# A change to a kernel

A Trainium2 kernel in raw Bass. Each change is traced through the code before it is run; then its result is given, and at the end why.

## The inputs

From the reference program:

~~~python
kernel_name = 'mk_metaformer_d4_conv_nchw256_r4_1cf09a'
~~~

The reference program's inputs, by name, type and shape:

~~~text
x: float32 [16, 64, 16, 16]
L0_conv_conv_up_w: float32 [32, 64, 3, 3]
L0_conv_conv_up_b: float32 [32]
L0_conv_centroids: float32 [32, 64]
L0_conv_upfc_w: float32 [64, 2048]
L0_conv_upfc_b: float32 [64]
L0_conv_t1_w: float32 [64, 128, 1, 1]
L0_conv_t1_b: float32 [64]
L0_conv_t2_w: float32 [64, 64, 1, 1]
L0_conv_t2_b: float32 [64]
L0_ffn_attention_mask: float32 [8, 1, 1, 1024]
L0_ffn_wr: float32 [64, 1]
L0_ffn_br: float32 [1]
L0_ffn_w1: float32 [64, 256]
L0_ffn_b1: float32 [256]
L0_ffn_w2: float32 [256, 64]
L0_ffn_b2: float32 [64]
L1_conv_w1: float32 [32, 64]
L1_conv_w2: float32 [64, 32]
L1_conv_w_enc: float32 [1, 64]
L1_conv_b_enc: float32 [1]
L1_ffn_gate_w: float32 [64, 16]
L1_ffn_gate_b: float32 [16]
L1_ffn_w1: float32 [16, 64, 128]
L1_ffn_w2: float32 [16, 64, 128]
L1_ffn_w3: float32 [16, 128, 64]
L2_conv_wq: float32 [128, 64]
L2_conv_wdw: float32 [64, 1, 3, 3]
L2_conv_wpw: float32 [256, 64]
L2_conv_wout: float32 [64, 128]
L2_conv_bout: float32 [64]
L2_ffn_Wr: float32 [64, 8]
L2_ffn_br: float32 [8]
L2_ffn_ln_g: float32 [8, 64]
L2_ffn_ln_b: float32 [8, 64]
L2_ffn_W1: float32 [8, 64, 256]
L2_ffn_b1: float32 [8, 256]
L2_ffn_W2: float32 [8, 256, 64]
L2_ffn_b2: float32 [8, 64]
L3_conv_w: float32 [64, 64, 3, 3]
L3_ffn_Wr: float32 [64, 8]
L3_ffn_br: float32 [8]
L3_ffn_W1: float32 [8, 64, 128]
L3_ffn_b1: float32 [8, 128]
L3_ffn_W2: float32 [8, 128, 64]
L3_ffn_b2: float32 [8, 64]
L3_ffn_gamma: float32 [64]
L3_ffn_beta: float32 [64]
~~~

## The kernel

This version passes the check below. Parts that the changes do not touch are left out, as marked.

~~~python
from contextlib import ExitStack, contextmanager
import concourse.bass as bass
from concourse import mybir
F32 = mybir.dt.float32
F32R = mybir.dt.float32r
I32 = mybir.dt.int32
ALU = mybir.AluOpType
ACT = mybir.ActivationFunctionType
X_AXIS = mybir.AxisListType.X
P = 128
B, C, H, W = 16, 64, 16, 16
PIX = H * W
TOK = B * PIX
NT = TOK // P
G = 4
TG = NT // G
BG = B // G
QG = BG // 2
CHUNK = 512
NCHUNK = TOK // CHUNK
PADW = W + 2
# ... lines 22 to 26 left out
E2, H2 = 8, 256
E3, H3 = 8, 128
HEADS, DH = 8, 16
INNER = HEADS * DH
def build(nc, a, out):
    ctx = ExitStack()
    with ctx:
# ... lines 34 to 45 left out
        def sb(name, shape, dt=F32, region="all"):
            size = 4
            for d in shape[1:]:
                size *= d
            at = BASE[region] + used[region]
            used[region] += (size + 31) // 32 * 32
            assert used[region] <= SIZE[region], (name, region, used[region])
            place[name] = at
            return nc.alloc_sbuf_tensor_at(name, shape, dt, offset=at)
# ... lines 55 to 64 left out
        def signals(*counts):
            made = {}
            for total, names in counts:
                for name in names.split():
                    handle, base = free.pop(0) if free else (sem(name), 0)
                    made[name] = Signal(handle, base)
                    made[name].total = total
                    made[name].lead = 0
            return made
        def retire(made):
            free.extend((x.sem, x.base + x.total) for name, x in made.items() if name[0] != "x")
        ps = ctx.enter_context(nc.psum_tensor("ps", [P, 8, 512], F32))
        ident = sb("ident", [P, P])
        ones = sb("ones", [P, P])
        neghalf = sb("neghalf", [P, NT])
        eps_c = sb("eps_c", [P, 4])
        band = sb("band", [P, 4])
        X = sb("X", [P, NT, C])
        XIN = sb("XIN", [P, B // 2, PIX])
        U = sb("U", [P, NT, C])
        Y = XIN[:, :, :].rearrange("p q s -> p (q s)").rearrange("p (t c) -> p t c", c=C)
        tok_tmp = [sb(f"tok_tmp{i}", [P, TG, C]) for i in range(2)]
        tok_split = [sb(f"tok_split{i}", [P, TG, 2, C], F32R) for i in range(2)]
        tokT = sb("tokT", [P, TOK], F32R)
        ST = sb("ST", [P, NT, 6])
        mean2x = sb("mean2x", [P, NT])
# ... lines 91 to 93 left out
        var = sb("var", [P, NT])
        vpe = sb("vpe", [P, NT])
        rstd = sb("rstd", [P, NT])
        nmean = sb("nmean", [P, NT])
        nmr = sb("nmr", [P, NT])
        n2 = sb("n2", [P, NT])
        n2b = sb("n2b", [P, NT])
        n2c = sb("n2c", [P, NT])
        rn = sb("rn", [P, NT])
# ... lines 103 to 178 left out
        r8 = [sb(f"r8{i}", [P, NT], region="mid") for i in range(8)]
# ... lines 180 to 192 left out
        wq_raw = sb("wq_raw", [INNER, C])
        wq_t = sb("wq_t", [P, INNER], region="mid")
        wq = sb("wq", [P, 2, INNER], F32R)
        wkv_raw = sb("wkv_raw", [INNER, 2, C])
        wkv = sb("wkv", [P, 2, INNER], region="mid")
        wo_raw = sb("wo_raw", [C, INNER])
        wo = sb("wo", [INNER, C], region="mid")
        b_o = sb("b_o", [P, C])
# ... lines 201 to 207 left out
        q_exp_buf = sb("q_exp_buf", [P, TG, INNER], region="late")
        qr = [sb(f"qr{i}", [P, TG * HEADS], region="late") for i in range(3)]
        q_T = sb("q_T", [INNER, TOK], region="late")
        kv_in = [sb(f"kv_in{i}", [P, CHUNK], region="late") for i in range(2)]
        k_exp = hid_buf[0:2]
        k_tok = [sb(f"k_tok{i}", [P, 4, INNER], region="late") for i in range(2)]
        v_tok = [sb(f"v_tok{i}", [P, 4, INNER], region="late") for i in range(2)]
        nkm = sb("nkm", [P, B], region="mid")
        ksum = sb("ksum", [P, B], region="mid")
        rks = sb("rks", [P, B], region="mid")
        CTX = sb("CTX", [INNER, B, INNER], region="late")
# ... lines 219 to 225 stand in the diff
        lnb = sb("lnb", [C, E2])
        b1_raw = sb("b1_raw", [2 * E2, P])
        b1_6 = sb("b1_6", [P, 2 * E2])
        b1_t = sb("b1_t", [P, 2 * E2])
        b2_6 = sb("b2_6", [P, E2 // 2])
        w1_raw = sb("w1_raw", [P, E2, H2], region="mid")
# ... lines 232 to 243 left out
        conv_copy = [sb(f"conv_copy{i}", [P, CHUNK], region="last") for i in range(2)]
# ... lines 245 to 255 left out
        im = [sb(f"im{i}", [B, E3], region="last") for i in range(8)]
        i1 = [sb(f"i1_{i}", [B, 1], region="last") for i in range(4)]
# ... lines 258 to 269 left out
        w1_pick = [sb(f"w1_pick{i}", [P, 2, H3], F32R, region="last") for i in range(8)]
        w2_pick = [sb(f"w2_pick{i}", [P, C], region="last") for i in range(8)]
        gelu_buf = [hid_buf[i // 2][:, (i % 2) * PIX:(i % 2 + 1) * PIX] for i in range(8)]
        sum_copy = [sb(f"sum_copy{i}", [P, PIX], region="last") for i in range(2)]
# ... lines 274 to 294 left out
        vlink, plink = vchain.link, pchain.link
        def bc(ap, n):
            return ap.unsqueeze(2).to_broadcast([ap.shape[0], ap.shape[1], n])
        def bcm(ap, n):
            return ap.unsqueeze(1).to_broadcast([ap.shape[0], n, ap.shape[1]])
# ... lines 300 to 307 left out
        def wwait(eng, key):
            eng.wait_ge(w_loaded[key][0], w_loaded[key][1])
# ... lines 310 to 337 left out
        s_cu, s_t, s_fc = [[sem(f"w_{part}_{step}") for step in ("ps", "copied", "split")] for part in ("cu", "t", "fc")]
# ... lines 339 to 367 left out
        def w0_scalar(act):
            act.wait_ge(s_cu[0], 1)
            src = ps[0:C, 0, 0:9 * K0].rearrange("p (t k) -> p t k", k=K0)
# ... lines 371 to 378 left out
            act.activation(centT[:, :], ps[0:C, 1, 3 * C:3 * C + K0], ACT.Copy).then_inc(s_t[1], 1)
        def fc_scalar(act):
            act.wait_ge(s_fc[0], 1)
            act.activation(fcT[:, :, :].rearrange("p j c -> p (j c)"), ps[:, 2:4, :].rearrange("p a b -> p (a b)"),
                           ACT.Copy).then_inc(s_fc[1], 1)
# ... lines 384 to 395 left out
        def ln_stats(dve, g, src, ready):
            t0, t1_ = g * TG, (g + 1) * TG
            for t in range(TG):
                last = dve.bn_stats(ST[:, t0 + t, :], src[:, t, :])
            vlink(last)
            st = ST[:, t0:t1_, :]
            dve.tensor_tensor(mean2x[:, t0:t1_], st[:, :, 1], st[:, :, 4], ALU.add)
            dve.tensor_tensor(mean_diff[:, t0:t1_], st[:, :, 1], st[:, :, 4], ALU.subtract)
            vlink(dve.tensor_tensor(m2_sum[:, t0:t1_], st[:, :, 2], st[:, :, 5], ALU.add))
            vlink(dve.scalar_tensor_tensor(m2_between[:, t0:t1_], mean_diff[:, t0:t1_], 0.25, mean_diff[:, t0:t1_], ALU.mult, ALU.mult))
            dve.scalar_tensor_tensor(var[:, t0:t1_], m2_sum[:, t0:t1_], 1.0 / C, m2_between[:, t0:t1_], ALU.mult,
                                     ALU.add).then_inc(ready.sem, 1)
        def ln_stats_of(dve, g, x_sem, var_sem, per=1):
            dve.wait_ge(*x_sem(per * (g + 1)))
            ln_stats(dve, g, X[:, g * TG:(g + 1) * TG, :], var_sem)
            dve.wait_ge(*var_sem(g + 1))
        def ln_rstd(pool, g, eps, ready, done):
            t0, t1_ = g * TG, (g + 1) * TG
            pool.wait_ge(*ready(g + 1))
            pool.tensor_tensor(nmean[:, t0:t1_], mean2x[:, t0:t1_], neghalf[:, t0:t1_], ALU.mult)
# ... lines 416 to 421 stand in the diff
                tt = g * TG + t
                last = act.activation(U[:, tt, :] if dst is None else dst[:, t, :], src[:, tt, :], ACT.Identity,
                                      bias=nmr[:, tt:tt + 1], scale=rstd[:, tt:tt + 1])
            last.then_inc(u_sem.sem, 1)
        STEPS = 6
        STEPS_AT = {9: (0,), 10: (1,), 11: (2, 3, 4), 13: (5,)}
        def chunk_stats(dve, i, src, ready, step):
# ... lines 429 to 438 left out
            else:
                vlink(dve.scalar_tensor_tensor(m2_between[:, sl], mean_diff[:, sl], 0.25, mean_diff[:, sl], ALU.mult, ALU.mult))
                dve.scalar_tensor_tensor(var[:, sl], m2_sum[:, sl], 1.0 / C, m2_between[:, sl], ALU.mult, ALU.add).then_inc(ready.sem, 1)
        def chunk_rstd(pool, i, eps, ready, done):
            sl = slice(4 * i, 4 * i + 4)
            pool.wait_ge(*ready(i + 1))
# ... lines 445 to 447 left out
            pool.tensor_tensor(nmr[:, sl], nmean[:, sl], rstd[:, sl], ALU.mult).then_inc(done.sem, 1)
        def chunk_norm(act, i, rstd_sem, u_sem, src=X, dst=U):
            act.wait_ge(*rstd_sem(i + 1))
# ... lines 451 to 453 left out
            last.then_inc(u_sem.sem, 1)
        def chunk_splits(dve, u_sem, fs_sem, ps_sem, groups):
            for g in groups:
                dve.wait_ge(*u_sem(2 * g + 2))
                if g >= 2:
                    dve.wait_ge(*ps_sem(2 * (g - 1)))
                split(dve, tok_split[g % 2], U[:, g * TG:(g + 1) * TG, :], fs_sem)
        def ln_norm_vector(dve, g, rstd_sem, u_sem, src=X, dst=None, by_dve=TG // 2):
            if by_dve:
                dve.wait_ge(*rstd_sem(g + 1))
            for t in range(by_dve):
                tt = g * TG + t
                last = dve.tensor_scalar(U[:, tt, :] if dst is None else dst[:, t, :], src[:, tt, :], rstd[:, tt:tt + 1],
                                         nmr[:, tt:tt + 1], ALU.mult, ALU.add)
            if by_dve:
                vlink(last)
            dve.wait_ge(*u_sem(g + 1))
        def ln_center(dve, g, src, dst):
            return dve.scalar_tensor_tensor(dst, bc(mean2x[:, g * TG:(g + 1) * TG], C), -0.5, src, ALU.mult, ALU.add)
        def split(dve, us, u, ready):
            vlink(dve.tensor_copy(us[:, :, 0, :], u))
            dve.tensor_tensor(us[:, :, 1, :], u, us[:, :, 0, :].bitcast(F32), ALU.subtract).then_inc(ready.sem, 1)
# ... lines 476 to 481 left out
        def to_padded(act, bank, xp, qi, done, extra_wait=None):
            v = ps[:, bank, :].rearrange("p (h r y x) -> p h r y x", h=2, r=2, x=W)
            for half in range(2):
                dst = xp[:, 2 * qi:2 * qi + 2, :].rearrange("p r (y x) -> p r y x", x=PADW)
# ... lines 486 to 501 left out
        def c0_vector(dve):
            dve.memset(b_cu[K0:C, :], 0.0).then_inc(s["consts"], 1)
            dve.wait_ge(s["consts"], NCONST)
            def stats(g):
                dve.wait_ge(s["xt_done"], g + 1)
                src = X[:, g * TG:(g + 1) * TG, :]
                ln_stats(dve, g, src, m["c0_var"])
            def norm(g):
                sl = slice(g * TG, (g + 1) * TG)
                src = X[:, sl, :]
# ... lines 512 to 631 left out
        def u_vector(dve):
            e0, e1, e2 = [x[:, :, :] for x in clus]
# ... lines 634 to 738 left out
        def t_vector(dve):
            wwait(dve, "b_t2")
            def hs(j):
# ... lines 742 to 744 left out
            def fin(g):
# ... lines 746 to 749 left out
                dve.tensor_tensor(mlp_out[g % 2][:, :, :], ps[:, 4 + g % 2, :].rearrange("p (t c) -> p t c", c=C),
                                  bcm(b_t2[:, :], TG), ALU.add).then_inc(m["t_o"].sem, 1)
# ... lines 752 to 775 left out
        def ln_pool(pool, eps, var_sem, rstd_sem):
            for g in range(G):
                ln_rstd(pool, g, eps, var_sem, rstd_sem)
        def ln_vector(dve, rstd_sem, u_sem, fs_sem, ps_sem, extra=None, by_dve=TG // 2):
            for g in range(G):
                sl = slice(g * TG, (g + 1) * TG)
                ln_norm_vector(dve, g, rstd_sem, u_sem, by_dve=by_dve)
                if g >= 2:
                    dve.wait_ge(*ps_sem(2 * (g - 1)))
# ... lines 785 to 791 stand in the diff
                    pe.wait_ge(*ft_sem(2 * g))
                else:
# ... lines 794 to 808 stand in the diff
                if g == 0:
                    for sem_, v in first_wait:
                        act.wait_ge(*sem_(v))
                for j in (2 * g, 2 * g + 1):
                    act.wait_ge(*ps_sem(j + 1))
                    if sums is None:
                        act.activation(tokT[:, j * CHUNK:(j + 1) * CHUNK], ps[:, j % 2, :], ACT.Copy).then_inc(ft_sem.sem, 1)
                        continue
                    for r in range(2):
                        src, dst = [x.rearrange("p (h r s) -> p r h s", h=2, r=2)[:, r, :, :]
                                    for x in (ps[:, j % 2, :], tokT[:, j * CHUNK:(j + 1) * CHUNK])]
                        last = act.activation(dst, src, ACT.Copy, accum_out=sums[:, 2 * j + r:2 * j + r + 1])
                    last.then_inc(ft_sem.sem, 1)
        def f_pool(pool):
            ln_pool(pool, 1e-5, m["f_var"], m["f_rstd"])
            for g in range(G):
                sl = slice(g * TG, (g + 1) * TG)
                pool.wait_ge(*m["f_fs"](g + 1))
                pool.tensor_tensor(X[:, sl, :], X[:, sl, :], U[:, sl, :], ALU.add).then_inc(m["f_u"].sem, 1)
        YB = (6, 5, 6, 5)
# ... lines 829 to 864 left out
        def f_scalar(act):
# ... lines 866 to 868 left out
            def gelu(j):
                for hc in range(2):
# ... lines 871 to 873 left out
                    act.activation(ffn_hid[j % 4][:, hc, :], ps[:, HID0[j % 2] + hc, :], ACT.Gelu_apprx_tanh,
                                   bias=b_f1[:, hc:hc + 1]).then_inc(m["f_h"].sem, 1)
# ... lines 876 to 890 left out
        def f_tensor(pe):
# ... lines 892 to 923 left out
                last.then_inc(m["f_y_ps"].sem, 1)
            def back(g):
# ... lines 926 to 928 left out
                for t in range(4):
                    dst = ps[:, YB[g], :].rearrange("p (j t c) -> p t j c", j=2, c=C)[:, t, :, :]
# ... lines 931 to 1006 left out
                dve.tensor_tensor(X[:, sl, :], X[:, sl, :], xc, ALU.add).then_inc(m["x3"].sem, 1)
                ln_stats_of(dve, g, m["x3"], e1["var"])
        def v_scalar(act):
# ... lines 1010 to 1013 left out
            act.activation(ba[0][:, :, :].rearrange("p b k -> p (b k)"), ps[0:C, 1, 0:C], ACT.Sigmoid,
                           bias=b_enc[:, :]).then_inc(m["v_a"].sem, 1)
            act.wait_ge(*m["v_s_ps"](1))
            act.activation(sg[:, :], ps[0:C, 3, 0:B], ACT.Sigmoid).then_inc(m["v_s"].sem, 1)
# ... lines 1018 to 1052 left out
        def router_tensor(pe, g, w2, ne, bank, done):
            for t in range(g * TG, (g + 1) * TG):
                at = t * 2 * ne
                last = pe.matmul(ps[:, bank + at // 512, at % 512:at % 512 + 2 * ne], tokT[:, t * P:(t + 1) * P],
                                 w2[:, :, :].rearrange("p h e -> p (h e)"), start=True, stop=True)
            last.then_inc(done.sem, 1)
# ... lines 1059 to 1063 left out
            last.then_inc(mm["dt_ps"].sem, 1)
        def router_logits(dve, mm, rts, half, ne, bias, bank, rescale=None):
# ... lines 1066 to 1075 left out
            dve.tensor_tensor(rt[1], rt[0], bc(r[0], ne), ALU.subtract).then_inc(mm["sub"].sem, 1)
# ... lines 1077 to 1106 left out
                dve.tensor_tensor(rt[5], rt[4], rt[7], ALU.add).then_inc(mm["top"].sem, 1)
# ... lines 1108 to 1110 left out
            act.activation(rts[half][2], rts[half][1], ACT.Exp).then_inc(mm["exp"].sem, 1)
# ... lines 1112 to 1123 left out
        def router_load(sp, mm, ne, i, landed):
            pairs = ne // 4
            dram = disp_dram[0 if ne == E1 else 1]
            for k in range(2):
                if i >= 1:
                    sp.wait_ge(*mm["w"](2 + (i - 1) * 2 * pairs + (k + 1) * pairs))
                for r in range(2):
                    src = dram[i, r * 2 * pairs + k * pairs:r * 2 * pairs + (k + 1) * pairs, :]
                    sp.dma_start(disp_all[r * C:(r + 1) * C, k, 0:pairs, :],
                                 src.unsqueeze(0).to_broadcast([C, pairs, CHUNK])).then_inc(landed[k], 16)
# ... lines 1134 to 1157 left out
        EXPERT1 = [t // 2 + PAIRS1 * (t % 2) for t in range(E1)]
        e1 = signals((G, "var rstd fs xu"), (2, "dt_ps dt sub exp top"), (G, "lg_ps"), (NCHUNK, "ft_ps ft x"), (N1, "h_ps h2_ps"),
                     (2 + N1, "act m1"), (4 + NCHUNK * PAIRS1, "o_ps"), (2 + NCHUNK * PAIRS1, "w"),
# ... lines 1161 to 1167 stand in the diff
        def e1_sync(sp):
            for h in range(2):
# ... lines 1170 to 1175 left out
        def e1_weights_vector(dve):
            dve.wait_ge(s["consts"], NCONST)
            wwait(dve, "gw")
            vlink(dve.tensor_copy(gw2[:, 0, :], gw[:, :]))
            dve.tensor_tensor(gw2[:, 1, :], gw[:, :], gw2[:, 0, :].bitcast(F32), ALU.subtract).then_inc(s_gw, 1)
        def e1_weights_scalar(act, step):
            k, i = step // 4, step % 4
            if step == 0:
                wwait(act, "w12")
            act.activation(w12[:, 0, k, 4 * i:4 * i + 4, :], w12_raw[:, k, 4 * i:4 * i + 4, :], ACT.Copy).then_inc(s_w12h, 1)
# ... lines 1186 to 1192 left out
        def e1_pool(pool):
            ln_pool(pool, 1e-5, e1["var"], e1["rstd"])
            hmask_pool(pool)
            def between(i, p):
                if i == 0 or (i == 1 and p == 1):
                    e = (PAIRS1 - 1) * i + p - 1
                    pool.wait_ge(*prep["hi"](e + 1))
                    pool.tensor_tensor(w1_6[:, 1, e, :], w1_whole[:, 1, e, :], w1_6[:, 0, e, :].bitcast(F32),
                                       ALU.subtract).then_inc(prep["lo"].sem, 1)
# ... lines 1202 to 1209 left out
        def experts_add(dve, mm, i):
            dve.wait_ge(*mm["ta"](i + 2))
            xs = X[:, bass.ts(i, 4), :]
            dve.tensor_tensor(xs, xs, out_sum[:, :, :], ALU.add).then_inc(mm["x"].sem, 1)
        def experts_finish(dve, mm, i):
# ... lines 1215 to 1258 stand in the diff
                vlink(dve.tensor_tensor(dw_lo[:, :], dw_raw[:, :], dw_hi[:, :].bitcast(F32), ALU.subtract))
                dve.tensor_tensor(wq[:, 1, :], wq_t[:, :], wq[:, 0, :].bitcast(F32), ALU.subtract)
                dve.tensor_tensor(gw2_6[:, 1, :], gw_6[:, :], gw2_6[:, 0, :].bitcast(F32), ALU.subtract)
# ... lines 1262 to 1264 left out
                last.then_inc(prep["att"].sem, 1)
        def prep_scalar(act, e):
            f = e // 2
            if e == 0:
                act.wait_ge(*prep["ln"](1))
                wwait(act, "e2w1")
            if e % 2 == 0:
                act.activation(w1_whole[:, 1, f, :], w1_raw[:, f, :], ACT.Copy, scale=lng[:, f:f + 1])
            else:
                act.activation(w1_6[:, 0, f, :], w1_raw[:, f, :], ACT.Copy, scale=lng[:, f:f + 1]).then_inc(prep["hi"].sem, 1)
        def e1_vector(dve):
# ... lines 1276 to 1321 left out
            chunk_splits(dve, m["d_u"], m["d_fs"], m["d_ft_ps"], (0, 1))
            experts_finish(dve, mm, NCHUNK - 1)
            for step in range(STEPS):
# ... lines 1325 to 1331 stand in the diff
            def chunk(i, prev, second=False):
                for e in range(E1):
# ... lines 1334 to 1349 left out
        def e1_tensor(pe):
# ... lines 1351 to 1353 left out
            pe.wait_ge(*m["x3"](G))
            ln_tensor(pe, mm["fs"], mm["ft_ps"], mm["ft"], then=lambda g: router_tensor(pe, g, gw2, E1, 6, mm["lg_ps"]))
            def hidden(i, e):
                for k in range(2):
                    pe.wait_ge(*mm[("act", "m1")[k]](i * E1 + (e + 1)))
                    for part in range(2):
                        last = pe.matmul(ps[:, 2 * k + e % 2, :], w12[:, part, k, EXPERT1[e], :], tokT[:, bass.ts(i, CHUNK)],
# ... lines 1361 to 1373 stand in the diff
                    pe.wait_ge(*mm["w"](i * PAIRS1 + (p + 1)))
                    for f in range(2):
# ... lines 1376 to 1399 left out
            for i in range(1, NCHUNK):
                chunk(i, i - 1)
# ... lines 1402 to 1408 stand in the diff
        def d_sync(sp):
            wdma(sp, "datt", wq_raw[:, :], a["L2_conv_wq"])
            wdma(sp, "datt", wkv_raw[:, :, :], a["L2_conv_wpw"].rearrange("(k p) c -> p k c", p=INNER))
            wdma(sp, "datt", wo_raw[:, :], a["L2_conv_wout"])
            for h in range(2):
                wdma(sp, "datt", dw_raw[h * C:(h + 1) * C, :], a["L2_conv_wdw"].rearrange("c i h w -> c (i h w)"))
            wdma(sp, "datt", b_o[:, :], a["L2_conv_bout"].unsqueeze(0).to_broadcast([P, C]))
        def hmask_pool(pool):
            pool.memset(hmask[:, :], 1.0).then_inc(m["d_hm"].sem, 1)
            hv = hmask[:, :].rearrange("p (h e) -> p h e", e=DH)
            pool.wait_ge(*m["d_hm"](1))
            pool.affine_select(out=hv, in_=hv, compare_op=ALU.is_ge, fill=0.0, base=0, pattern=[[-DH, HEADS], [0, DH]],
                               channel_multiplier=1).then_inc(m["d_hm"].sem, 1)
            pool.wait_ge(*m["d_hm"](2))
            pool.affine_select(out=hv, in_=hv, compare_op=ALU.is_ge, fill=0.0, base=DH - 1, pattern=[[DH, HEADS], [0, DH]],
                               channel_multiplier=-1).then_inc(m["d_hm"].sem, 1)
        ROUND = 1.5 * 2 ** 23
        def quantise(dve, step):
            if step == 0:
                wwait(dve, "cw")
# ... lines 1429 to 1455 left out
                vlink(dve.tensor_scalar(cw_q1, cw_q[:, :], 7.0, -7.0, ALU.min, ALU.max))
                vlink(dve.tensor_scalar(cw_q[:, :], cw_q1, amax[3][:, :], None, ALU.mult))
# ... lines 1458 to 1467 stand in the diff
                for j in range(2):
                    dve.wait_ge(*m["d_ql_ps"](2 * g + j + 1))
# ... lines 1470 to 1472 left out
                for j in range(2):
                    dve.tensor_tensor(q_logit[:, 4 * j:4 * j + 4, :].rearrange("p t (h d) -> p (t h) d", d=DH),
                                      ps[:, 2 + j, :].rearrange("p (t d) -> p t d", d=DH),
                                      bc(qr[0][:, j * 32:(j + 1) * 32], DH), ALU.subtract).then_inc(m["d_ql"].sem, 1)
            def q_norm(g):
                dve.wait_ge(*m["d_qe"](g + 1))
# ... lines 1479 to 1482 left out
                dve.tensor_tensor(qe, qe, bc(qr[1][:, :], DH), ALU.mult).then_inc(m["d_qn"].sem, 1)
# ... lines 1484 to 1496 left out
            for j in range(NCHUNK):
# ... lines 1498 to 1501 left out
                if j < 2:
                    chunk_splits(dve, m["d_u"], m["d_fs"], m["d_ft_ps"], (2 + j,))
# ... lines 1504 to 1507 left out
                quantise(dve, j)
            ctx_out(NCHUNK - 1)
# ... lines 1510 to 1523 stand in the diff
                    act.wait_ge(*m["d_cv_ps"](2 * (g - 1)))
                for j in range(2):
                    act.wait_ge(*m["d_ft_ps"](2 * g + j + 1))
                    act.activation(tokT[:, (2 * g + j) * CHUNK:(2 * g + j + 1) * CHUNK], ps[:, j, :], ACT.Copy)
                    to_padded(act, j, padded_img[g % 2], j, m["d_xp"])
            def q_exp(g):
# ... lines 1530 to 1532 left out
                act.activation(q_exp_buf[:, :, :].rearrange("p t c -> p (t c)"), q_logit[:, :, :].rearrange("p t c -> p (t c)"),
                               ACT.Exp).then_inc(m["d_qe"].sem, 1)
            def q_move(g):
                for j in range(2):
                    act.wait_ge(*m["d_qt_ps"](2 * g + j + 1))
                    act.activation(q_T[:, (2 * g + j) * CHUNK:(2 * g + j + 1) * CHUNK], ps[:, j, :], ACT.Copy).then_inc(m["d_qt"].sem, 1)
            def kd(j):
# ... lines 1540 to 1542 left out
                act.activation(kv_in[j % 2][:, :], ps[:, 4, :], ACT.Copy).then_inc(m["d_kd"].sem, 1)
            def kexp(j):
# ... lines 1545 to 1547 left out
                act.activation(v_tok[j % 2][:, :, :].rearrange("p t c -> p (t c)"), ps[:, 6, :], ACT.Copy).then_inc(m["d_v"].sem, 1)
                act.wait_ge(*m["d_km"](j + 1))
                for r in range(2):
                    b = 2 * j + r
                    last = act.activation(k_exp[j % 2][:, r * PIX:(r + 1) * PIX], ps[:, 5, r * PIX:(r + 1) * PIX], ACT.Exp,
                                          bias=nkm[:, b:b + 1], accum_out=ksum[:, b:b + 1])
                last.then_inc(m["d_ke"].sem, 1)
            def kt(j):
                act.wait_ge(*m["d_kt_ps"](j + 1))
                act.activation(k_tok[j % 2][:, :, :].rearrange("p t c -> p (t c)"), ps[:, 7, :], ACT.Copy).then_inc(m["d_kt"].sem, 1)
# ... lines 1558 to 1571 left out
            wwait(act, "datt")
            for j in range(NCHUNK):
                act.wait_ge(*m["d_o_ps"](j + 1))
# ... lines 1575 to 1583 stand in the diff
            def tr(g):
                pe.wait_ge(*m["d_fs"](g + 1))
                if g >= 1:
                    pe.wait_ge(*m["d_xp"](2 * g))
                transpose_tiles(pe, tok_split[g % 2], (0, 1), m["d_ft_ps"])
# ... lines 1589 to 1609 left out
            def kv(j):
                pe.wait_ge(*m["d_kd"](j + 1))
                if j >= 1:
                    pe.wait_ge(*m["d_ke"](j))
                    pe.wait_ge(*m["d_v"](j))
                pe.matmul(ps[:, 5, :], wkv[:, 0, :], kv_in[j % 2][:, :], start=True, stop=True).then_inc(m["d_k_ps"].sem, 1)
# ... lines 1616 to 1634 left out
            def qtr(g):
                pe.wait_ge(*m["d_qn"](g + 1))
# ... lines 1637 to 1659 left out
            def att(j):
# ... lines 1661 to 1664 left out
                for r in range(2):
                    b = 2 * j + r
                    image = lambda cols: cols.rearrange("p (h r s) -> p r h s", h=2, r=2)[:, r, :, :]
                    last = pe.matmul(image(ps[:, 2 + j % 2, :]), CTX[:, b, :], image(q_T[:, j * CHUNK:(j + 1) * CHUNK]),
                                     start=True, stop=True)
                last.then_inc(m["d_o_ps"].sem, 1)
            def proj(j):
# ... lines 1672 to 1678 stand in the diff
                last.then_inc(m["d_y_ps"].sem, 1)
            att(0)
            for j in range(NCHUNK):
                if j + 1 < NCHUNK:
                    att(j + 1)
                proj(j)
        retire(e1)
# ... lines 1686 to 1692 stand in the diff
        def e2_sync(sp):
            for h in range(2):
                wdma(sp, "e2s", gw_6[h * C:(h + 1) * C, :], a["L2_ffn_Wr"])
                wdma(sp, "e2s", lng_raw[:, h * C:(h + 1) * C], a["L2_ffn_ln_g"])
            wdma(sp, "e2s", b_gw_6[:, :], a["L2_ffn_br"].unsqueeze(0).to_broadcast([P, E2]))
            wdma(sp, "e2s", lnb_raw[:, :], a["L2_ffn_ln_b"])
            wdma(sp, "e2s", b1_raw[:, :], a["L2_ffn_b1"].rearrange("e (h p) -> (e h) p", p=P))
            sp.wait_ge(*m["x3"](1))
            for r in range(2):
                wdma(sp, "e2b", b2_6[r * C:(r + 1) * C, :], a["L2_ffn_b2"][r * PAIRS2:(r + 1) * PAIRS2, :].rearrange("p c -> c p"))
            for h in range(2):
                wdma(sp, "e2w1", w1_raw[h * C:(h + 1) * C, :, :], a["L2_ffn_W1"].rearrange("e d h -> d e h"))
# ... lines 1705 to 1709 left out
                    router_store(sp, e1, E1, range(4, 8), 1, s_stored[0])
                router_load(sp, e1, E1, i, s_landed[0])
# ... lines 1712 to 1722 stand in the diff
                    pool.tensor_tensor(w1_8[:, :, 1, :], w1_8raw[:, :, :], w1_8[:, :, 0, :].bitcast(F32), ALU.subtract).then_inc(m["q_i8lo"].sem, 1)
                if i >= 1 and p == 1:
                    chunk_rstd(pool, i - 1, eps_c, m["q_var"], m["q_rstd"])
            add_weighed(pool, e2, PAIRS2, between)
            chunk_rstd(pool, NCHUNK - 1, eps_c, m["q_var"], m["q_rstd"])
        def taps_tensor(pe, u):
            wv = cw_q[:, :].rearrange("o (c t) -> o t c", t=9)
            if u == 1:
                pe.wait_ge(*m["d_cw"](1))
# ... lines 1732 to 1739 left out
        def taps_vector(dve, u):
# ... lines 1741 to 1751 left out
            if u == 12:
                vlink(dve.tensor_copy(cw[:, :, 0, :], cw_t[:, :, :]))
            if u == 13:
# ... lines 1755 to 1773 stand in the diff
            wwait(dve, "e2b")
            def weigh(i, p):
# ... lines 1776 to 1778 left out
            def chunk(i, prev):
                for p in range(PAIRS2):
# ... lines 1781 to 1789 left out
                    if p == 1:
                        experts_finish(dve, mm, prev)
                        for step in range(STEPS):
                            chunk_stats(dve, prev, X, m["q_var"], step)
# ... lines 1794 to 1798 left out
            experts_finish(dve, mm, NCHUNK - 1)
            for step in range(STEPS):
# ... lines 1801 to 1815 stand in the diff
            def chunk(i, prev):
                for u in range(U2):
# ... lines 1818 to 1820 left out
                    act.activation(hid_buf[u % 8][:, :], ps[:, u % 4, :], ACT.Gelu, bias=b1_6[:, unit:unit + 1]).then_inc(mm["act"].sem, 1)
                    if u == 7 and prev is None:
                        router_move(act, mm, 0, 6)
                    if u == 12 and prev is None:
                        wwait(act, "i8")
                        act.activation(w1_8[:, :, 0, :], w1_8raw[:, :, :], ACT.Copy).then_inc(m["q_i8hi"].sem, 1)
# ... lines 1827 to 1829 left out
            with act.Fori(1, NCHUNK) as i:
                chunk(i, i - 1)
# ... lines 1832 to 1838 stand in the diff
                for part in range(2):
                    last = pe.matmul(ps[:, u % 4, :], w1_6[:, part, e, h * P:(h + 1) * P], tokT[:, bass.ts(i, CHUNK)],
                                     start=(part == 0), stop=(part == 1))
                last.then_inc(mm["h_ps"].sem, 1)
            pe.wait_ge(*prep["lo"](E2))
# ... lines 1844 to 1854 left out
            def chunk(i, prev):
                for p in range(PAIRS2):
                    for u in range(4 * p, 4 * p + 4):
                        hidden(i, u)
                    if p == 1 and prev is None:
                        router_transpose(pe, mm, route2, 0, (6,))
                        wwait(pe, "e2w2")
# ... lines 1862 to 2079 left out
        def i_scalar(act):
# ... lines 2081 to 2090 left out
            def gelu(two, p):
                for n in range(4):
# ... lines 2093 to 2095 left out
                    act.activation(gelu_buf[u], ps[:, HB[n], 0:PIX], ACT.Gelu,
                                   bias=b1u[:, n % 2, bass.ds(two * 4 + (2 * p + n // 2), 1)]).then_inc(m["i_h"].sem, 1)
            def move(two, p):
                act.wait_ge(*m["i_y_ps"](two * 8 + (4 * p + 12)))
                act.wait_ge(*m["i_t_ps"](two * 2 + (p + 1)))
                act.activation(sum_copy[p][:, :], ps[:, SUM[p], 0:PIX], ACT.Identity,
                               bias=b2u[:, bass.ds(two * 2 + p, 1)]).then_inc(m["i_yc"].sem, 1)
# ... lines 2103 to 2279 left out
~~~

## The check

Each version is built for the chip and then run in the instruction-level simulator with its race detector on. The run must end, and the outputs must be finite and agree with the reference within bounds. A version can fail by a data race, a semaphore race, a deadlock, NaN or inf, wrong values, a read of memory that it has not written, or a refusal by the build. The simulator fills memory that was never written with NaN and refuses most reads of bytes that still belong to an earlier tile. The race detector takes semaphore waits and drains, with what follows from them, as order. Queue order serves between TensorE's matmuls and transposes, except in the row-tile case below; on another engine it does not order a compute instruction's write after an earlier compute instruction's read, whatever the distance. It also counts as data races, when nothing orders them, two engines on one PSUM bank and 32-partition quadrant, reads included; two matmuls from different row tiles of one tiling mode into one bank and quadrant; and two Pool instructions in which different Q7 cores both read or both write the same 16 partitions, the cores being counted from each operand's start partition. A wait on an engine's compute instruction covers its earlier compute instructions. Most reads of SBUF or PSUM bytes last written under another tensor's name are refused, padding included.

## Change 1, to the kernel above

~~~diff
--- before.py
+++ after.py
@@ -219,7 +219,6 @@
         gw_6 = sb("gw_6", [P, E2])
         gw2_6 = sb("gw2_6", [P, 2, E2], F32R)
         b_gw_6 = sb("b_gw_6", [P, E2])
-        gsum = sb("gsum", [P, E2])
         lng_raw = sb("lng_raw", [E2, P])
         lnb_raw = sb("lnb_raw", [E2, C])
         lng = sb("lng", [P, E2])
@@ -416,6 +415,17 @@
             plink(pool.tensor_scalar(vpe[:, t0:t1_], var[:, t0:t1_], eps, None, ALU.add))
             plink(pool.tensor_tensor(rstd[:, t0:t1_], vpe[:, t0:t1_], neghalf[:, t0:t1_], ALU.pow))
             pool.tensor_tensor(nmr[:, t0:t1_], nmean[:, t0:t1_], rstd[:, t0:t1_], ALU.mult).then_inc(done.sem, 1)
+        def ln_twice_rstd(pool, g, eps, ready, done):
+            t0, t1_ = g * TG, (g + 1) * TG
+            pool.wait_ge(*ready(g + 1))
+            pool.tensor_tensor(nmean[:, t0:t1_], mean2x[:, t0:t1_], neghalf[:, t0:t1_], ALU.mult)
+            plink(pool.tensor_scalar(vpe[:, t0:t1_], var[:, t0:t1_], 1.0 + eps, eps * eps, ALU.mult, ALU.add))
+            plink(pool.tensor_tensor(rstd[:, t0:t1_], vpe[:, t0:t1_], neghalf[:, t0:t1_], ALU.pow))
+            pool.tensor_tensor(nmr[:, t0:t1_], nmean[:, t0:t1_], rstd[:, t0:t1_], ALU.mult).then_inc(done.sem, 1)
+        def ln_once_rstd(pool, g, eps, done):
+            sl = slice(g * TG, (g + 1) * TG)
+            plink(pool.tensor_scalar(n2[:, sl], var[:, sl], eps, None, ALU.add))
+            pool.tensor_tensor(rn[:, sl], n2[:, sl], neghalf[:, sl], ALU.pow).then_inc(done.sem, 1)
         def ln_norm(act, g, rstd_sem, u_sem, src=X, dst=None, by_dve=TG // 2):
             act.wait_ge(*rstd_sem(g + 1))
             for t in range(by_dve, TG):
@@ -785,7 +795,7 @@
                 split(dve, tok_split[g % 2], U[:, sl, :], fs_sem)
                 if extra:
                     extra(g, sl)
-        def ln_tensor(pe, fs_sem, ps_sem, ft_sem, first_wait=(), then=None):
+        def ln_tensor(pe, fs_sem, ps_sem, ft_sem, first_wait=(), then=None, fill=None):
             for g in range(G):
                 pe.wait_ge(*fs_sem(g + 1))
                 if g >= 1:
@@ -794,15 +804,15 @@
                     for sem_, v in first_wait:
                         pe.wait_ge(*sem_(v))
                 transpose_tiles(pe, tok_split[g % 2], (0, 1), ps_sem)
+                if fill:
+                    fill(pe, g)
                 if g >= 1 and then:
                     then(g - 1)
             if then:
                 pe.wait_ge(*ft_sem(2 * G))
                 then(G - 1)
-        def ln_scalar(act, rstd_sem, u_sem, ps_sem, ft_sem, first_wait=(), sums=None, by_dve=TG // 2, then=None):
+        def ln_scalar(act, rstd_sem, u_sem, ps_sem, ft_sem, first_wait=(), sums=None, by_dve=TG // 2):
             ln_norm(act, 0, rstd_sem, u_sem, by_dve=by_dve)
-            if then:
-                then(act)
             for g in range(G):
                 if g + 1 < G:
                     ln_norm(act, g + 1, rstd_sem, u_sem, by_dve=by_dve)
@@ -1161,7 +1171,7 @@
                      (1 + NCHUNK * (PAIRS1 - 1), "acc"), (1 + NCHUNK, "t_ps ta"))
         e1["o_ps"].lead = 4
         s_stored, s_landed = [sem(f"disp_stored{k}") for k in range(2)], [[sem(f"disp_landed{k}{h}") for h in range(2)] for k in range(2)]
-        prep = signals((1, "filled ln bias_ps bias att"), (E2, "hi lo"))
+        prep = signals((1, "filled ln moved bias_ps bias att"), (E2, "hi lo"))
         s_w12 = sem("w12_split")
         s_w12h = sem("w12_hi")
         s_gw = sem("gw_split")
@@ -1215,44 +1225,47 @@
             experts_sum(dve, mm, i)
             experts_add(dve, mm, i)
             dve.wait_ge(*mm["x"](i + 1))
-        AT_WO, AT_GSUM = 3 * INNER, 3 * INNER + C
-        AT_B1, AT_LNG = AT_GSUM + E2, AT_GSUM + 3 * E2
-        AT_LNB, AT_BIAS = AT_LNG + E2, AT_LNG + 2 * E2
+        AT_WO, AT_B1 = 3 * INNER, 3 * INNER + C
+        AT_LNG = AT_B1 + 2 * E2
+        AT_LNB = AT_LNG + E2
         def prep_tensor(pe):
-            pe.wait_ge(*m["x3"](1))
+            pe.wait_ge(*m["v_s"](1))
             wwait(pe, "datt")
             wwait(pe, "e2s")
-            pe.transpose(ps[:, 4, AT_LNG:AT_LNG + E2], lng_raw[:, :], ident[0:E2, 0:E2])
-            pe.transpose(ps[0:C, 4, AT_LNB:AT_LNB + E2], lnb_raw[:, :], ident[0:E2, 0:E2])
-            pe.transpose(ps[0:C, 4, 0:INNER], wq_raw[:, :], ident[:, :])
+            pe.transpose(ps[:, 3, AT_LNG:AT_LNG + E2], lng_raw[:, :], ident[0:E2, 0:E2])
+            pe.transpose(ps[0:C, 3, AT_LNB:AT_LNB + E2], lnb_raw[:, :], ident[0:E2, 0:E2])
+            pe.transpose(ps[0:C, 3, 0:INNER], wq_raw[:, :], ident[:, :])
             for k in range(2):
-                pe.transpose(ps[0:C, 4, (1 + k) * INNER:(2 + k) * INNER], wkv_raw[:, k, :], ident[:, :])
-            pe.transpose(ps[:, 4, AT_WO:AT_WO + C], wo_raw[:, :], ident[0:C, 0:C])
-            pe.matmul(ps[:, 4, AT_GSUM:AT_GSUM + E2], ones[0:C, :], gw_6[0:C, :], start=True, stop=True)
-            pe.transpose(ps[:, 4, AT_B1:AT_B1 + 2 * E2], b1_raw[:, :], ident[0:2 * E2, 0:2 * E2]).then_inc(prep["filled"].sem, 1)
-            pe.wait_ge(*prep["ln"](1))
-            wwait(pe, "e2w1")
-            for u in range(2 * E2):
-                last = pe.matmul(ps[:, 4, AT_BIAS + u:AT_BIAS + u + 1], w1_raw[0:C, u // 2, (u % 2) * P:(u % 2 + 1) * P],
+                pe.transpose(ps[0:C, 3, (1 + k) * INNER:(2 + k) * INNER], wkv_raw[:, k, :], ident[:, :])
+            pe.transpose(ps[:, 3, AT_WO:AT_WO + C], wo_raw[:, :], ident[0:C, 0:C])
+            pe.transpose(ps[:, 3, AT_B1:AT_B1 + 2 * E2], b1_raw[:, :], ident[0:2 * E2, 0:2 * E2]).then_inc(prep["filled"].sem, 1)
+        def bias_tensor(pe, g):
+            if g >= 2:
+                return
+            if g == 0:
+                pe.wait_ge(*prep["ln"](1))
+                wwait(pe, "e2w1")
+                pe.wait_ge(*m["d_v"](NCHUNK))
+            for u in range(g * E2, (g + 1) * E2):
+                last = pe.matmul(ps[:, 6, u:u + 1], w1_raw[0:C, u // 2, (u % 2) * P:(u % 2 + 1) * P],
                                  lnb[:, u // 2:u // 2 + 1], start=True, stop=True)
-            last.then_inc(prep["bias_ps"].sem, 1)
+            if g == 1:
+                last.then_inc(prep["bias_ps"].sem, 1)
         def prep_ln(act):
             act.wait_ge(*prep["filled"](1))
-            act.activation(lng[:, :], ps[:, 4, AT_LNG:AT_LNG + E2], ACT.Copy)
-            act.activation(lnb[:, :], ps[0:C, 4, AT_LNB:AT_LNB + E2], ACT.Copy).then_inc(prep["ln"].sem, 1)
+            act.activation(lng[:, :], ps[:, 3, AT_LNG:AT_LNG + E2], ACT.Copy)
+            act.activation(lnb[:, :], ps[0:C, 3, AT_LNB:AT_LNB + E2], ACT.Copy).then_inc(prep["ln"].sem, 1)
         def prep_vector(dve, g):
             if g == 1:
-                dve.wait_ge(*prep["bias_ps"](1))
+                dve.wait_ge(*prep["filled"](1))
                 for h in range(2):
                     hs = slice(h * C, (h + 1) * C)
-                    dve.tensor_copy(wq_t[hs, :], ps[0:C, 4, 0:INNER])
+                    dve.tensor_copy(wq_t[hs, :], ps[0:C, 3, 0:INNER])
                     dve.tensor_copy(ident2[hs, :], ident[hs, hs])
-                    dve.tensor_copy(wkv[hs, :, :].rearrange("p k i -> p (k i)"), ps[0:C, 4, INNER:3 * INNER])
-                dve.tensor_copy(gsum[:, :], ps[:, 4, AT_GSUM:AT_GSUM + E2])
+                    dve.tensor_copy(wkv[hs, :, :].rearrange("p k i -> p (k i)"), ps[0:C, 3, INNER:3 * INNER])
                 dve.tensor_copy(dw_hi[:, :], dw_raw[:, :])
-                vlink(dve.tensor_copy(b1_t[:, :], ps[:, 4, AT_B1:AT_B1 + 2 * E2]))
-                dve.tensor_copy(wo[:, :], ps[:, 4, AT_WO:AT_WO + C])
-                dve.tensor_tensor(b1_6[:, :], b1_t[:, :], ps[:, 4, AT_BIAS:AT_BIAS + 2 * E2], ALU.add).then_inc(prep["bias"].sem, 1)
+                dve.tensor_copy(b1_t[:, :], ps[:, 3, AT_B1:AT_B1 + 2 * E2])
+                dve.tensor_copy(wo[:, :], ps[:, 3, AT_WO:AT_WO + C]).then_inc(prep["moved"].sem, 1)
                 dve.tensor_copy(wq[:, 0, :], wq_t[:, :])
                 vlink(dve.tensor_copy(gw2_6[:, 0, :], gw_6[:, :]))
             if g == 2:
@@ -1325,7 +1338,8 @@
                 chunk_stats(dve, NCHUNK - 1, X, m["d_var"], step)
         def e1_scalar(act):
             mm = e1
-            ln_scalar(act, mm["rstd"], mm["xu"], mm["ft_ps"], mm["ft"], by_dve=0, then=prep_ln)
+            prep_ln(act)
+            ln_scalar(act, mm["rstd"], mm["xu"], mm["ft_ps"], mm["ft"], by_dve=0)
             act.sem_inc(mm["act"].sem, 2)
             router_scalar(act, mm, route1, 0)
             router_scalar(act, mm, route1, 1)
@@ -1361,13 +1375,13 @@
                                          start=(part == 0), stop=(part == 1))
                     last.then_inc(mm[("h_ps", "h2_ps")[k]].sem, 1)
             pe.wait_ge(s_w12, 8)
+            pe.wait_ge(*prep["moved"](1))
             hidden(0, 0)
             hidden(0, 1)
             pe.sem_inc(mm["o_ps"].sem, 4)
             pe.sem_inc(mm["t_ps"].sem, 1)
             router_transpose(pe, mm, route1, 0, (5, 6))
             wwait(pe, "w3")
-            pe.wait_ge(*prep["bias"](1))
             def outp(i, q):
                 pe.wait_ge(*mm["m1"](i * E1 + (4 * q + 6)))
                 for p in (2 * q, 2 * q + 1):
@@ -1402,7 +1416,7 @@
             outp(NCHUNK - 1, E1 // 4 - 1)
             back(NCHUNK - 1)
         retire(sig3)
-        sig5 = signals((G, "d_fs d_qe d_qn d_y x5"), (3, "d_hm"), (1, "d_cw"),
+        sig5 = signals((G, "d_fs d_qe d_qn d_xo x5"), (3, "d_hm"), (1, "d_cw"),
                        (NCHUNK, "d_var d_rstd d_u d_ft_ps d_xp d_ql_ps d_ql d_qt_ps d_qt d_cv_ps d_kd d_k_ps d_km d_ke d_v_ps d_v d_kt_ps d_kt"),
                        (NCHUNK, "d_c_ps d_c d_o_ps d_g d_y_ps"))
         m.update(sig5)
@@ -1458,10 +1472,6 @@
             if step == 7:
                 vlink(dve.tensor_tensor(cw_q1, cw_q[:, :], cw_raw, ALU.subtract))
                 dve.tensor_tensor(cw_q[:, :], cw_raw, cw_q1, ALU.add).then_inc(m["d_cw"].sem, 1)
-        def second_stats(dve, g):
-            ln_norm_vector(dve, g, e2["rstd"], e2["xu"])
-            ln_stats(dve, g, U[:, g * TG:(g + 1) * TG, :], e2["var2"])
-            dve.wait_ge(*e2["var2"](g + 1))
         def d_vector(dve):
             dve.wait_ge(*m["d_hm"](3))
             def q_center(g):
@@ -1510,14 +1520,18 @@
             for g in range(G):
                 sl = slice(g * TG, (g + 1) * TG)
                 dve.wait_ge(*m["d_y_ps"](2 * g + 2))
-                dve.tensor_tensor(tok_tmp[g % 2][:, :, :], ps[:, 4 + g % 2, :].rearrange("p (t c) -> p t c", c=C), bcm(b_o[:, :], TG),
-                                  ALU.add).then_inc(m["d_y"].sem, 1)
-                dve.wait_ge(*m["d_y"](g + 1))
-                dve.tensor_tensor(X[:, sl, :], X[:, sl, :], tok_tmp[g % 2][:, :, :], ALU.add).then_inc(m["x5"].sem, 1)
+                dve.wait_ge(*m["d_xo"](g + 1))
+                dve.tensor_tensor(X[:, sl, :], X[:, sl, :], ps[:, 4 + g % 2, :].rearrange("p (t c) -> p t c", c=C),
+                                  ALU.add).then_inc(m["x5"].sem, 1)
                 ln_stats_of(dve, g, m["x5"], e2["var"])
                 if g >= 1:
-                    second_stats(dve, g - 1)
-            second_stats(dve, G - 1)
+                    e2_front(dve, g - 1)
+            e2_front(dve, G - 1)
+        def e2_front(dve, g):
+            ln_norm_vector(dve, g, e2["rstd"], e2["xu"])
+            if g >= 2:
+                dve.wait_ge(*e2["ft_ps"](2 * (g - 1)))
+            split(dve, tok_split[g % 2], U[:, g * TG:(g + 1) * TG, :], e2["fs"])
         def d_scalar(act):
             def padded(g):
                 if g >= 2:
@@ -1575,9 +1589,8 @@
                 if j >= 2:
                     act.wait_ge(*m["d_y_ps"](j - 1))
                 act.activation(k_exp[j % 2][:, :], ps[:, 2 + j % 2, :], ACT.Gelu).then_inc(m["d_g"].sem, 1)
-                if j % 2 == 1 and j >= 3:
-                    ln_norm(act, j // 2 - 1, e2["rstd"], e2["xu"])
-            ln_norm(act, G - 1, e2["rstd"], e2["xu"])
+                if j % 2 == 1 and j >= 5:
+                    ln_norm(act, j // 2 - 2, e2["rstd"], e2["xu"])
         def d_tensor(pe):
             pe.wait_ge(*e1["ta"](NCHUNK + 1))
             pe.wait_ge(*prep["att"](1))
@@ -1672,7 +1685,7 @@
                 g = j // 2
                 pe.wait_ge(*m["d_g"](j + 1))
                 if g >= 2 and j % 2 == 0:
-                    pe.wait_ge(*m["d_y"](g - 1))
+                    pe.wait_ge(*m["x5"](g - 1))
                 for t in range(4):
                     o = (j % 2) * 4 + t
                     last = pe.matmul(ps[:, 4 + g % 2, o * C:(o + 1) * C], k_exp[j % 2][:, t * P:(t + 1) * P], wo[:, :], start=True, stop=True)
@@ -1686,7 +1699,7 @@
         U2 = 2 * E2
         PAIRS2 = E2 // 2
         EXPERT2 = [t // 4 + PAIRS2 * (t % 4 // 2) for t in range(U2)]
-        e2 = signals((G, "var rstd xu var2 rstd2 xu2 fs"), (G, "lg_ps"), (1, "sub exp top dt_ps dt"), (NCHUNK, "ft_ps ft x"),
+        e2 = signals((G, "var rstd xu once fs"), (G, "lg_ps"), (1, "sub exp top dt_ps dt"), (NCHUNK, "ft_ps ft x"),
                      (4 + NCHUNK * U2, "act"), (NCHUNK * U2, "h_ps"), (2 + NCHUNK * PAIRS2, "o_ps w"),
                      (1 + NCHUNK * (PAIRS2 - 1), "acc"), (1 + NCHUNK, "t_ps ta"))
         e2["o_ps"].lead = 2
@@ -1712,11 +1725,18 @@
             sp.wait_ge(*e1["x"](NCHUNK))
             wdma(sp, "e2w2", w2_6[:, :, :, :], a["L2_ffn_W2"].rearrange("e (h p) o -> p e h o", p=P))
         def e2_pool(pool):
-            ln_rstd(pool, 0, 1e-5, e2["var"], e2["rstd"])
-            for g in range(G):
-                if g + 1 < G:
-                    ln_rstd(pool, g + 1, 1e-5, e2["var"], e2["rstd"])
-                ln_rstd(pool, g, 1e-5, e2["var2"], e2["rstd2"])
+            wwait(pool, "datt")
+            for g in range(G):
+                sl = slice(g * TG, (g + 1) * TG)
+                pool.wait_ge(*m["d_u"](2 * g + 2))
+                pool.tensor_tensor(X[:, sl, :], X[:, sl, :], bcm(b_o[:, :], TG), ALU.add).then_inc(m["d_xo"].sem, 1)
+            for g in (0, 1):
+                ln_twice_rstd(pool, g, 1e-5, e2["var"], e2["rstd"])
+            ln_once_rstd(pool, 0, 1e-5, e2["once"])
+            for g in (2, 3):
+                ln_twice_rstd(pool, g, 1e-5, e2["var"], e2["rstd"])
+            for g in (1, 2, 3):
+                ln_once_rstd(pool, g, 1e-5, e2["once"])
             def between(i, p):
                 if i == 0 and p == 1:
                     pool.wait_ge(*m["q_i8hi"](1))
@@ -1755,19 +1775,15 @@
                 dve.tensor_tensor(cw[:, :, 1, :], cw_t[:, :, :], cw[:, :, 0, :].bitcast(F32), ALU.subtract).then_inc(m["q_w"].sem, 1)
         def e2_vector(dve):
             mm = e2
-            for g in range(G):
-                ln_norm_vector(dve, g, mm["rstd2"], mm["xu2"], src=U, dst=tok_tmp[g % 2], by_dve=3)
-                if g >= 2:
-                    dve.wait_ge(*mm["ft_ps"](2 * (g - 1)))
-                split(dve, tok_split[g % 2], tok_tmp[g % 2][:, :, :], mm["fs"])
             dve.sem_inc(mm["w"].sem, 2)
             dve.sem_inc(mm["ta"].sem, 1)
             def rescale(dve, r1, r2):
-                dve.tensor_tensor(r8[6][:, :], vpe[:, :], rstd[:, :], ALU.mult)
-                vlink(dve.tensor_scalar(r8[7][:, :], mean2x[:, :], 0.5, None, ALU.mult))
-                dve.tensor_tensor(r2, bc(r8[7][:, :], E2), bcm(gsum[:, :], NT), ALU.mult)
-                vlink(dve.tensor_tensor(r1, r1, bc(r8[6][:, :], E2), ALU.mult))
-                vlink(dve.tensor_tensor(r1, r1, r2, ALU.add))
+                dve.wait_ge(*mm["once"](G))
+                vlink(dve.tensor_tensor(r8[6][:, :], vpe[:, :], rstd[:, :], ALU.mult))
+                vlink(dve.tensor_tensor(r8[7][:, :], r8[6][:, :], rn[:, :], ALU.mult))
+                vlink(dve.tensor_tensor(r1, r1, bc(r8[7][:, :], E2), ALU.mult))
+            dve.wait_ge(*prep["bias_ps"](1))
+            dve.tensor_tensor(b1_6[:, :], b1_t[:, :], ps[:, 6, 0:2 * E2], ALU.add).then_inc(prep["bias"].sem, 1)
             router_logits(dve, mm, route2, 0, E2, b_gw_6[:, :], 7, rescale)
             for step in range(TOP2_STEPS):
                 router_top2(dve, mm, route2, 0, E2, step)
@@ -1801,15 +1817,12 @@
                 chunk_stats(dve, NCHUNK - 1, X, m["q_var"], step)
         def e2_scalar(act):
             mm = e2
-            for g in range(G + 1):
-                if g < G:
-                    if g >= 2:
-                        act.wait_ge(*mm["fs"](g - 1))
-                    ln_norm(act, g, mm["rstd2"], mm["xu2"], src=U, dst=tok_tmp[g % 2], by_dve=3)
-                if g >= 1:
-                    for j in (2 * g - 2, 2 * g - 1):
-                        act.wait_ge(*mm["ft_ps"](j + 1))
-                        act.activation(tokT[:, j * CHUNK:(j + 1) * CHUNK], ps[:, j % 2, :], ACT.Copy).then_inc(mm["ft"].sem, 1)
+            for g in range(G):
+                for j in (2 * g, 2 * g + 1):
+                    act.wait_ge(*mm["ft_ps"](j + 1))
+                    act.activation(tokT[:, j * CHUNK:(j + 1) * CHUNK], ps[:, j % 2, :], ACT.Copy).then_inc(mm["ft"].sem, 1)
+                if g + 2 < G:
+                    ln_norm(act, g + 2, mm["rstd"], mm["xu"])
             act.wait_ge(*prep["bias"](1))
             act.sem_inc(mm["act"].sem, 4)
             router_scalar(act, mm, route2, 0)
@@ -1832,7 +1845,7 @@
             chunk_norm(act, NCHUNK - 1, m["q_rstd"], m["q_u"])
         def e2_tensor(pe):
             mm = e2
-            ln_tensor(pe, mm["fs"], mm["ft_ps"], mm["ft"], then=lambda g: router_tensor(pe, g, gw2_6, E2, 7, mm["lg_ps"]))
+            ln_tensor(pe, mm["fs"], mm["ft_ps"], mm["ft"], then=lambda g: router_tensor(pe, g, gw2_6, E2, 7, mm["lg_ps"]), fill=bias_tensor)
             def hidden(i, u):
                 e, h = EXPERT2[u], u % 2
                 pe.wait_ge(*mm["act"](i * U2 + (u + 1)))
~~~

### Trace

1. Hunks in order.
- `gsum` is removed.
- `ln_twice_rstd` and `ln_once_rstd` are added on Pool; the second writes `n2` and `rn`.
- `ln_tensor` gains `fill`, and `ln_scalar` loses `then`.
- `prep` gains `moved` (total 1).
- `prep_tensor` moves from bank 4 to bank 3 and waits `v_s(1)` in place of `x3(1)`.
- The bias matmuls become `bias_tensor` into bank 6 in the e2 phase.
- `prep_vector` waits `filled`, drops gsum, drops the `vlink` around the `b1_t` copy, and increments `moved` at `wo`.
- `prep_ln` runs first in `e1_scalar`.
- PE waits `moved` before `hidden(0, 0)`.
- `d_y` becomes `d_xo`, and `b_o` is added to X on Pool.
- `second_stats` becomes `e2_front`.
- The e2 signals lose var2, rstd2, xu2 and gain `once`.
- `rescale`, `e2_scalar` and `e2_tensor` follow.

2. Is the algebra right? One norm gives variance v/(v+eps), so normalising twice scales by 1/sqrt(v + eps(v+eps)) = (v(1+eps)+eps²)^-0.5. That is `1.0 + eps, eps * eps, ALU.mult, ALU.add`, then pow. The once-normed logit is the twice-normed one times sqrt(vpe)·(v+eps)^-0.5, which is `vpe*rstd` times `rn`. The inner mean is zero, so gsum is not needed. The values agree.

3. Does bank 3 hold the layout? INNER is 128. wq and wkv fill 0..384, wo ends at 448, b1 at 464, lng at 472 and lnb at 480, out of 512 columns. The earlier bank 3 read shown is `ps[0:C, 3, 0:B]`, which increments `v_s`, and PE waits for that. Other v-phase users are left out. The later writer is `hidden(0, 1)` with k=1 (2·1+1=3), which comes after `pe.wait_ge(*prep["moved"](1))`.

4. ACT and VectorE both read bank 3 now; are they ordered? The old `bias_ps` wait came after `ln`, and the new wait on `filled` does not. In `ln_vector`, though, each group calls `ln_norm_vector`, ending in `dve.wait_ge(*u_sem(g + 1))`, before `extra`. ACT issues `prep_ln` before the `ln_norm` that increments `xu`. At g=1 the wait for xu ≥ 2 covers ACT's two copies, provided the left-out call passes `prep_vector` as `extra`. That read pair is ordered.

5. Does `prep_ln` in front of `ln_norm` deadlock? `filled` needs `v_s`, datt and e2s. `e2_sync` issues its e2s loads before its own `x3(1)` wait. The bias matmuls, which need e2w1, are no longer in this path. No cycle appears.

6. The VectorE order inside `prep_vector`, g=1, in the new text is:
- h=0: `wq_t[0:64]`, ident2, wkv
- h=1: `wq_t[64:128]`, ident2, wkv
- `dw_hi`
- `b1_t`, now plain
- `wo` with `then_inc(prep["moved"].sem, 1)`
- `dve.tensor_copy(wq[:, 0, :], wq_t[:, :])`
- `vlink` on gw2_6

The question is what orders the read of `wq_t` after its two writes. In the old text `vlink(dve.tensor_copy(b1_t...))` stood between them. A wait after that copy covers the earlier copies on the engine, so `wq_t` was complete. The new text removes that link because `b1_6` has moved away, but the wq copy still depends on it. `then_inc` on `wo` is only an increment; VectorE does not wait for `moved`, PE does. The next link is on gw2_6, after the wq read. The wait for `filled` comes before the writes.

7. Could queue order close it? The Trainium skill's VectorE page says that the drain between operations does not make a same-engine read-after-write safe, and that the compiler also wants a semaphore there. It does report that one intervening operation removed the stale read on silicon, and here five stand between. The check, however, takes semaphore waits and drains, with what follows from them, as order; queue order serves between TensorE's matmuls and transposes (the row-tile case apart), not for a VectorE read after a VectorE write. The code itself links its dependent pairs: `vlink(dve.tensor_copy(us[:, :, 0, :], u))` before the subtract, and gw2_6 before its low half. So the pair on `wq_t` is unordered, on every schedule.

8. `dw_hi`, `b1_t` and `wq` part 0 are read later, past the gw2_6 link. A wait there covers the earlier copies, so only the `wq_t` pair is exposed.

9. `bias_tensor` writes bank 6 in e2. PE waits `d_v(NCHUNK)`, the last ACT read shown of bank 6 in the d phase. g=0 does units 0..7, g=1 does 8..15, then `bias_ps`. VectorE waits it, reads `ps[:, 6, 0:16]` and increments `bias`. ACT waits `bias` before `act.sem_inc(mm["act"].sem, 4)`, and `hidden` waits on `act`, so the later router transpose into bank 6 follows. `w1_raw` is now read later; which bytes share its region is left out, but `r8`, in the same "mid" region, is also live in e2.

10. Pool's `d_xo` writes X after `d_u(2g+2)`, which is after the ACT norm reads and, through `d_var` and `d_rstd`, after the VectorE statistics. VectorE waits `d_xo(g+1)` before adding bank 4+g%2. PE waits `x5(g-1)` for those banks: j=4 waits 1, j=6 waits 2. Ordered.

11. `e2_front` progress. ACT does norm 0 at j=5 and norm 1 at j=7, and in `e2_scalar` norm 2 after group 0's copies and norm 3 after group 1's. VectorE calls front 0 at g=1, front 1 at g=2, front 2 at g=3 and front 3 last. Front 2 waits `ft_ps(2)` and `xu(3)`; front 3 waits `ft_ps(4)`, and PE's g=1 needs `ft(2)`, which ACT gives before norm 2. Pool gives rstd 1, 2, then once 0, then 3, 4. Every wait has an earlier giver.

12. Counts: rstd, xu, fs, var and once each get G; `moved`, `bias` and `bias_ps` get one each. `rescale` waits `once(G)` before reading `rn`, and later writers of `vpe` come after `q_var`. These hold.

13. Weighing: the one fault found is the VectorE read of `wq_t` with no wait after its writes, met in every run during e1. The race detector should report it as a data race. What speaks against it is the distance of five instructions, should the detector forgive a read that far behind its write. The forecast is a data race.

Verdict before the run: it fails with a data race (chance of passing: 24 in 100).

### Result

The version failed with a data race.

~~~text
RaceCondition: Single-core race (core 0)
READ(wq_t_200) without proper synchronization with prior op WRITE(wq_t_200) which is DVE instruction #415, but this READ is only synchronized with DVE instructions through #413.
Prior Instruction I-3262 : DVE TensorCopy wait:S[f_y_ps]>=5 out=[dt.float32@wq_t_200_set:[[128, 64], [1, 128]]] in=[dt.float32@ps_set+1536:[[4096, 64], [1, 128]]] 
Current Instruction I-3271 : DVE TensorCopy out=[dt.float32r@wq_201_set:[[256, 128], [1, 128]]] in=[dt.float32@wq_t_200_set:[[128, 128], [1, 128]]] 
~~~

## Trying a fix

Step 6 of the trace already found this. The WRITE is VectorE instruction #415, the copy into `wq_t[hs, :]` on 64 partitions from offset 1536 (bank 3); the READ is the copy into `wq[:, 0, :]`, synchronised only through #413. The `vlink` removed around the `b1_t` copy must return.

~~~diff
--- before.py
+++ after.py
@@ -1265,5 +1265,5 @@
                     dve.tensor_copy(wkv[hs, :, :].rearrange("p k i -> p (k i)"), ps[0:C, 3, INNER:3 * INNER])
                 dve.tensor_copy(dw_hi[:, :], dw_raw[:, :])
-                dve.tensor_copy(b1_t[:, :], ps[:, 3, AT_B1:AT_B1 + 2 * E2])
+                vlink(dve.tensor_copy(b1_t[:, :], ps[:, 3, AT_B1:AT_B1 + 2 * E2]))
                 dve.tensor_copy(wo[:, :], ps[:, 3, AT_WO:AT_WO + C]).then_inc(prep["moved"].sem, 1)
                 dve.tensor_copy(wq[:, 0, :], wq_t[:, :])
~~~

The link after the `b1_t` copy covers both earlier halves of `wq_t`, so the read into `wq` becomes ordered, as it was before the change. The `wo` copy and its increment of `moved` stay as they are, and no space moves. The remaining risk is a fault that this early stop hid: the later read of `w1_raw`, the bias matmuls in bank 6, or the new Pool additions to `X`. The traced waits for these hold, so a pass is likelier. Chance of passing: 80 in 100.

The patched version passed the check.

The pass confirms that the missing order on `wq_t` was the fault and that no second one stood behind it for this check; the patched version was not run on a chip. The patch cures with a true wait. The body of `vlink` is among the left-out lines; that it makes VectorE wait is read from its uses and from the passing run. "must return" is too strong: a wait on `moved` after the `wo` copy would also order the read. "The traced waits for these hold" says too much for `w1_raw`: step 9 left open which bytes share its region, and only the run speaks for it.

## Why change 1 failed

The deciding rule comes from the check and the code's own links: on VectorE a read after a write needs a wait or a drain. Before the change, the link on the `b1_t` copy was there for `b1_6`, and it protected the `wq_t` read as well.

On a chip this is likely only the checker's objection. The Trainium skill's VectorE page says one intervening operation removed the stale read, and its model of held instructions makes `dw_hi` (output at quadrant 0, after `wkv` at quadrant 2) start only once all earlier ones finish. It also says the compiler wants a semaphore there. Not run.

The trace in hindsight. Step 6 decided it and holds: it asked what orders the `wq_t` read and saw that `then_inc` is no wait. Step 7's "five stand between" holds for the second half's write (ident2, wkv, `dw_hi`, `b1_t`, `wo`); the message names the first half's write, with eight between. The result settles step 13's doubt: distance earns no pardon. Step 4 rested on a left-out call passing `prep_vector` as `extra`, and steps 3 and 9 on left-out users of bank 3 and of the "mid" region; the patched version's run found no race there.

To carry over. When a change moves or unlinks an instruction whose `vlink` also covered earlier VectorE writes, list every later VectorE access that relied on that link and find the wait or drain that orders it; a `then_inc` that only another engine waits on does not by itself hold VectorE.
